# A change to a kernel

A Trainium2 kernel in raw Bass. Each change is traced through the code before it is run; then its result is given, and at the end why.

## The inputs

The reference program's inputs, by name, type and shape:

~~~text
x: float32 [8, 128, 512]
ctx_4096: float32 [8, 128, 512]
pos_BxS2: int32 [8, 128]
mask_BxSxS2_bk0: bool [8, 128, 128]
mask_Bx1x4096_ff1: float32 [8, 1, 512]
mask_BxSxS2_ik0: int32 [8, 128, 128]
L0_xattn_position_bias: float32 [32, 128, 128]
L0_xattn_ln_weight: float32 [512]
L0_xattn_w_q: float32 [4096, 512]
L0_xattn_w_k: float32 [4096, 512]
L0_xattn_w_v: float32 [4096, 512]
L0_xattn_w_out: float32 [512, 4096]
L0_ffn_W_base: float32 [512, 512]
L0_ffn_b_base: float32 [512]
L0_ffn_W_router: float32 [8, 512]
L0_ffn_b_router: float32 [8]
L0_ffn_lora_A: float32 [8, 512, 16]
L0_ffn_lora_B: float32 [8, 16, 512]
L1_xattn_Wq: float32 [64, 128]
L1_xattn_bq: float32 [64]
L1_xattn_Wk: float32 [64, 128]
L1_xattn_bk: float32 [64]
L1_xattn_Wv: float32 [64, 128]
L1_xattn_bv: float32 [64]
L1_xattn_Wo: float32 [128, 64]
L1_xattn_bo: float32 [128]
L1_ffn_weight: int8 [512, 512]
L1_ffn_weight_scales: float16 [512]
L1_ffn_bias: float16 [1, 512]
L2_xattn_Wq: float32 [512, 4096]
L2_xattn_Wk: float32 [512, 1024]
L2_xattn_Wv: float32 [512, 1024]
L2_xattn_Wo: float32 [4096, 512]
L2_ffn_w1: float32 [1376, 512]
L2_ffn_w2: float32 [1376, 512]
L2_ffn_w3: float32 [512, 1376]
L3_xattn_Wq: float32 [512, 4096]
L3_xattn_Wk: float32 [512, 1024]
L3_xattn_Wv: float32 [512, 1024]
L3_xattn_Wo: float32 [4096, 512]
L3_xattn_q_norm_w: float32 [128]
L3_xattn_k_norm_w: float32 [128]
L3_ffn_A_w: float32 [512, 512]
L3_ffn_B_w: float32 [512, 512]
L3_ffn_Wq_w: float32 [16, 512]
L3_ffn_keys: float32 [64, 16]
~~~

## The kernel

This version passes the check below. Parts that the changes do not touch are left out, as marked.

~~~python
import math
from contextlib import ExitStack
import numpy as np
import concourse.bass as bass
from concourse import mybir
F32 = mybir.dt.float32
F32R = mybir.dt.float32r
BF16 = mybir.dt.bfloat16
F16 = mybir.dt.float16
I32 = mybir.dt.int32
I8 = mybir.dt.int8
U8 = mybir.dt.uint8
# ... lines 13 to 15 left out
P = 128
NB = 8
D = 512
DC = D // P
NT = NB * P
BANK = 512
H = 32
HI, LO = 0, 1
# ... lines 24 to 33 left out
class Steps:
    def __init__(self, engine, sem, base=0):
        self.engine, self.sem, self.base, self.n = engine, sem, base, 0
    def mark(self, ins):
        ins.then_inc(self.sem, 1)
        self.n += 1
    def wait(self):
        self.engine.wait_ge(self.sem, self.base + self.n)
# ... lines 42 to 56 left out
def mm3(nc, out, lhs, rhs, first=True, last=True):
    for i, (a, b) in enumerate(PASSES):
        ins = nc.tensor.matmul(out, lhs(a), rhs(b), start=first and i == 0, stop=last and i == 2)
    return ins
def load_stage(nc, x, ident, ctx_t, x_in, ident_in, ctxt_in):
# ... lines 62 to 65 left out
    with nc.Block() as block:
        @block.sync
        def _(sp):
            sp.dma_start(raw[:, :, :], ctxt_in.rearrange("(c p) t -> p c t", p=P)).then_inc(ctx_loaded, 16)
            sp.dma_start(x[:, :, :], x_in.rearrange("b t d -> t b d")).then_inc(loaded, 16)
            sp.dma_start(ident[:, :], ident_in).then_inc(loaded, 16)
# ... lines 72 to 78 left out
        def _(dve):
            for c in range(DC):
                dve.wait_ge(hi_done, c + 1)
                nc.vector.tensor_tensor(ctx_t[:, LO, c, :], raw[:, c, :],
                                        ctx_t[:, HI, c, :].bitcast(F32), ALU.subtract).then_inc(lo_done, 1)
# ... lines 84 to 111 left out
def norm_stage(nc, name, x, ident, h_t, lnw_in=None):
# ... lines 113 to 117 left out
    h_ready, tp_ready, hi_done, lo_done, own = (st.sem(n) for n in ("h_ready", "tp_ready", "hi_done", "lo_done", "own"))
# ... lines 119 to 204 left out
        self.before = g * per + n if n or not isinstance(g, int) else g * per
        self.through = g * per + (n + 1)
        self.slot = n % 2
# ... lines 208 to 276 left out
def attention_stage(nc, plan, x, ident, ctx_t, h_t, pieces_in, mask_in=None, bias_in=None, rope_sb=None, kq_norm_in=None):
# ... lines 278 to 332 left out
    ptr = st.ps("ptr", [P, 2, BANK])
    pout = st.ps("pout", [P, 2, BANK])
    raw_loaded = [st.sem("raw_loaded0"), st.sem("raw_loaded1")]
    (split_done, a_ready, a_hi, a_used, s_ready, shift_ready, exp_done, inv_ready, norm_done,
     t_ready, t_hi, t_used, o_ready, o_hi, o_used, own, pool_set, pool_own) = (st.sem(n) for n in (
# ... lines 338 to 348 left out
    class Orders:
        def __init__(self, g=None, last=False):
            first = g is None
# ... lines 352 to 366 left out
    with nc.Block() as block:
# ... lines 368 to 397 left out
        def _(pool):
            def split_piece(key, place, steps):
# ... lines 400 to 407 left out
                pool.sem_inc(piece_seen, 1)
                steps.mark(nc.gpsimd.tensor_scalar(dst(HI), src, 1.0, 0.0, ALU.mult, ALU.add))
                steps.wait()
                nc.gpsimd.tensor_tensor(dst(LO), src, dst(HI).bitcast(F32), ALU.subtract).then_inc(split_done, 1)
# ... lines 412 to 508 left out
        def _(pe):
# ... lines 510 to 567 left out
            def transpose(j, head, t):
                pe.wait_ge(norm_done, head * 2 + (t * 2 // NS + 1))
                flat = prob[:, j % 2, :, :].rearrange("p b k -> p (b k)")
                pe.wait_ge(t_used, head * NS + (t + 1))
                for i in range(4):
                    ins = nc.tensor.transpose(ptr[:, t % 2, i * P:(i + 1) * P],
                                              flat[:, t * BANK + i * P:t * BANK + (i + 1) * P], ident[:, :])
                ins.then_inc(t_ready, 1)
            def weighed(j, head, n):
# ... lines 577 to 587 left out
                ins.then_inc(o_ready, 1)
# ... lines 589 to 624 left out
            def group(g, last):
                o = Orders(g, last)
                for j in range(hpg):
# ... lines 628 to 632 left out
                    def scores(tiles):
                        score_tiles((j + 1) % 2, kv_head, head + 1, tiles)
# ... lines 635 to 669 left out
                    if qknorm and kv_next:
                        pe.wait_ge(split_done, o.w["v", 1, 0].through)
                        for key in plan.joint_keys([("ss", j + 2)])[:-1]:
# ... lines 673 to 678 left out
                            if key == ("kt", 2):
                                parts_ready(o, ("kt", 1))
                                scores((0, 1))
                    elif qknorm and q_next:
                        query_squares(o, j + 2, count)
                    if out_now:
                        pe.wait_ge(split_done, o.w["o", j].through)
                        pe.wait_ge(o_used, (head + 1) * 2 + 2)
                        if qknorm and kv_next:
# ... lines 688 to 691 left out
                            scores((2, 3))
# ... lines 693 to 700 left out
        def _(act):
# ... lines 702 to 717 left out
            def keys_hi(o):
                for key in plan.k_keys():
                    dst = kt[:, key[1], HI, key[2] * BANK:(key[2] + 1) * BANK]
                    (rotated_hi if rope else hi)(o, key, dst)
# ... lines 722 to 750 left out
            def weight_hi(head, t):
                act.wait_ge(t_ready, head * NS + (t + 1))
                nc.scalar.activation(pt[:, t % 2, HI, :], ptr[:, t % 2, :], ACT.Copy).then_inc(t_hi, 1)
            def weighed_hi(j, head, n):
                act.wait_ge(o_ready, head * 2 + (n + 1))
# ... lines 756 to 766 left out
            else:
                keys_hi(o)
            exps(0, 0, range(NS))
            values_hi(o)
            def group(g, last):
                o = Orders(g, last)
                for j in range(hpg):
# ... lines 774 to 805 left out
                    if kv_next:
                        keys_hi(o)
# ... lines 808 to 814 left out
        def _(dve):
            def lo(o, key, dst, hi_part, scale=None):
                dve.wait_ge(a_hi, o.hi[key].through)
                src = pa[:, o.a[key].slot, :]
                if scale is None:
                    nc.vector.tensor_tensor(dst, src, hi_part.bitcast(F32), ALU.subtract).then_inc(a_used, 1)
                else:
                    nc.vector.scalar_tensor_tensor(dst, src, scale, hi_part.bitcast(F32), ALU.mult,
                                                   ALU.subtract).then_inc(a_used, 1)
            def rotate(o, key):
# ... lines 825 to 836 left out
                dve.sem_inc(a_used, 1)
            def rotated_lo(o, key, dst, hi_part):
                tile = key[2] + (2 if key[0] == "k" else 0)
                dve.wait_ge(rot_hi, o.rot[key].through)
                nc.vector.tensor_tensor(dst, rot[:, tile, 0, :], hi_part.bitcast(F32), ALU.subtract).then_inc(rot_lo, 1)
            def query_lo(o, head, half):
                if rope:
                    rotate(o, ("q", head, half))
                else:
                    cols = slice(half * BANK, (half + 1) * BANK)
                    lo(o, ("q", head, half), qt[:, head % 2, LO, cols], qt[:, head % 2, HI, cols])
            def rotated_query_lo(o, head, half):
                cols = slice(half * BANK, (half + 1) * BANK)
                rotated_lo(o, ("q", head, half), qt[:, head % 2, LO, cols], qt[:, head % 2, HI, cols])
            def keys_lo(o):
                if rope:
                    for key in plan.k_keys():
                        rotate(o, key)
                for key in plan.k_keys():
                    cols = slice(key[2] * BANK, (key[2] + 1) * BANK)
                    (rotated_lo if rope else lo)(o, key, kt[:, key[1], LO, cols], kt[:, key[1], HI, cols])
            def joint_lo(o, key, steps):
                n = key[1]
                if key[0] == "kt":
                    cols = slice(n * BANK, (n + 1) * BANK)
                    lo(o, key, kt[:, 0, LO, cols], kt[:, 0, HI, cols], kw[:, :])
# ... lines 863 to 866 left out
                nc.vector.tensor_tensor(v[:, LO, 2 * n:2 * n + 2, :], src[:, :, 1, :],
                                        v[:, HI, 2 * n:2 * n + 2, :].bitcast(F32), ALU.subtract).then_inc(a_used, 1)
# ... lines 869 to 872 left out
            def norm_keys(o, t):
                dve.wait_ge(rs_ready, o.ms["kn", t].through)
                nc.vector.tensor_tensor(kn[:, t % 2, :, :], kn[:, t % 2, :, :],
                                        krs[:, t, :, None].broadcast_to([P, 4, P]), ALU.mult).then_inc(kn_ready, 1)
            def values_lo(o):
                for key in plan.v_keys():
                    blocks = slice(key[1] * plan.v_per, (key[1] + 1) * plan.v_per)
                    lo(o, key, v[:, LO, blocks, :].rearrange("p b n -> p (b n)"),
# ... lines 881 to 905 left out
            def inverse(slot, head, steps, halves=(0, 1)):
                if NS == 4:
                    for half in halves:
                        bs = slice(half * 4, half * 4 + 4)
                        dve.wait_ge(exp_done, head * NS + 2 * (half + 1))
                        nc.vector.reciprocal(inv[:, slot, bs], total[:, slot, bs]).then_inc(inv_ready, 1)
                    return
                dve.wait_ge(exp_done, head + 1)
                if not biased:
                    nc.vector.reciprocal(inv[:, slot, :], total[:, slot, :]).then_inc(inv_ready, 1)
                    return
                steps.mark(nc.vector.reciprocal(inv[:, slot, :], total[:, slot, :]))
                steps.wait()
                nc.vector.tensor_tensor(inv[:, slot, :], inv[:, slot, :], valid[:, slot, :], ALU.mult).then_inc(inv_ready, 1)
            def weight_lo(head, t):
                dve.wait_ge(t_hi, head * NS + (t + 1))
                nc.vector.tensor_tensor(pt[:, t % 2, LO, :], ptr[:, t % 2, :], pt[:, t % 2, HI, :].bitcast(F32),
                                        ALU.subtract).then_inc(t_used, 1)
            def weighed_lo(j, head, n):
                dve.wait_ge(o_hi, head * 2 + (n + 1))
                cols = slice(n * BANK, (n + 1) * BANK)
                nc.vector.tensor_tensor(ot[:, j % plan.out_every, LO, cols], pout[:, n, :],
                                        ot[:, j % plan.out_every, HI, cols].bitcast(F32),
                                        ALU.subtract).then_inc(o_used, 1)
# ... lines 930 to 934 left out
            def query_scale(o, head):
# ... lines 936 to 940 left out
                dve.sem_inc(a_used, 1)
            NORMED_AFTER = {("kv", 2): 0, ("kv", 4): 1, ("kv", 6): 2, ("kt", 2): 3}
            dve.sem_inc(t_used, 2)
            dve.sem_inc(o_used, 2)
# ... lines 945 to 947 left out
            steps = Steps(dve, own)
# ... lines 949 to 961 left out
            else:
                keys_lo(o)
# ... lines 964 to 968 left out
            def group(g, last):
                o = Orders(g, last)
                steps = Steps(dve, own, g * own_group + own_first)
                for j in range(hpg):
# ... lines 973 to 1012 left out
                    else:
                        weighed_lo(j, head, 1)
                        if kv_next:
                            if rope:
                                rotated_query_lo(o, j + 2, 0)
                            keys_lo(o)
# ... lines 1019 to 1048 left out
def rope_stage(nc, cos, sin, pos_in, iota_in, tables_in):
# ... lines 1050 to 1058 left out
    loaded, own, split_done, hot_ready, made, copied = (
        st.sem(n) for n in ("loaded", "own", "split_done", "hot_ready", "made", "copied"))
    with nc.Block() as block:
        @block.sync
        def _(sp):
            sp.dma_start(pos_i[:, :], pos_in.rearrange("(o b) t -> o (b t)", o=1).broadcast_to([P, NT])
# ... lines 1065 to 1069 left out
        def _(dve):
            steps = Steps(dve, own)
# ... lines 1072 to 1080 left out
            nc.vector.tensor_tensor(pair[:, LO, :, :, :], tab[:, :, :, :], pair[:, HI, :, :, :].bitcast(F32),
                                    ALU.subtract).then_inc(split_done, 1)
# ... lines 1083 to 1092 left out
        def _(pe):
            pe.wait_ge(split_done, 1)
            pe.wait_ge(hot_ready, DC)
            for w in range(2):
                for half in range(2):
                    for c in range(DC):
                        for part in (HI, LO):
                            ins = nc.tensor.matmul(acc[:, w, half, :], pair[:, part, c, w, :],
                                                   hot[:, c, half * BANK:(half + 1) * BANK],
                                                   start=c == 0 and part == HI, stop=c == DC - 1 and part == LO)
# ... lines 1103 to 1105 left out
def ffn0_stage(nc, x, ident, h_t, base_in, side_in, lora_b_in, b_base_in, b_router_in):
# ... lines 1107 to 1129 left out
    (loaded, loaded_side, side_split, base_split, side_ready, side_used, own, gate_ready, tr_ready, tr_hi, tr_lo,
     out_ready, out_used, ranked) = (st.sem(n) for n in (
         "loaded", "loaded_side", "side_split", "base_split", "side_ready", "side_used", "own", "gate_ready",
         "tr_ready", "tr_hi", "tr_lo", "out_ready", "out_used", "ranked"))
    with nc.Block() as block:
        @block.sync
        def _(sp):
            sp.dma_start(raw_side[:, :, :], side_in.rearrange("(c p) n -> p c n", p=P)).then_inc(loaded_side, 16)
            sp.dma_start(b_router[:, :], b_router_in.rearrange("(o n) -> o n", o=1).broadcast_to([P, E0])
# ... lines 1139 to 1141 left out
            sp.dma_start(b_base[:, :], b_base_in.rearrange("(o n) -> o n", o=1).broadcast_to([P, D])).then_inc(loaded, 16)
        @block.gpsimd
        def _(pool):
# ... lines 1145 to 1150 left out
            nc.gpsimd.tensor_tensor(base[:, LO, :, :], raw[:, :, :], base[:, HI, :, :].bitcast(F32),
                                    ALU.subtract).then_inc(base_split, 1)
            nc.gpsimd.tensor_tensor(lora_b[:, LO, :], raw_b[:, :], lora_b[:, HI, :].bitcast(F32),
                                    ALU.subtract).then_inc(base_split, 1)
        @block.tensor
        def _(pe):
# ... lines 1157 to 1165 left out
            for b in range(NB):
# ... lines 1167 to 1171 left out
                if b % 4 == 0:
                    pe.wait_ge(gate_ready, 1)
                    for i in range(4):
                        ins = nc.tensor.transpose(p_tr[:, b // 4, i * P:(i + 1) * P], low[:, b + i, :], ident[:, :])
# ... lines 1176 to 1180 left out
        def _(act):
            for t in range(2):
                act.wait_ge(tr_ready, t + 1)
                nc.scalar.activation(gated[:, HI, 4 * t:4 * t + 4, :].rearrange("p b n -> p (b n)"), p_tr[:, t, :],
                                     ACT.Copy).then_inc(tr_hi, 1)
        @block.vector
        def _(dve):
            steps = Steps(dve, own)
# ... lines 1189 to 1191 left out
            nc.vector.tensor_tensor(side[:, LO, :, :], raw_side[:, :, :], side[:, HI, :, :].bitcast(F32),
                                    ALU.subtract).then_inc(side_split, 1)
# ... lines 1194 to 1206 left out
            ranks = rank[:, None, :].broadcast_to([P, NB, E0])
# ... lines 1208 to 1215 left out
            steps.mark(nc.vector.tensor_tensor(sup[:, :, :], ranks, count[:, :, None].broadcast_to([P, NB, E0]), ALU.is_equal))
            steps.mark(nc.vector.reciprocal(rcount[:, :], count[:, :]))
# ... lines 1218 to 1224 left out
            steps.mark(nc.vector.tensor_tensor(z[:, :, :], z[:, :, :], tau[:, :, None].broadcast_to([P, NB, E0]), ALU.subtract))
# ... lines 1226 to 1230 left out
            gate = z[:, :, :].rearrange("p b e -> p (b e)")[:, :, None].broadcast_to([P, NB * E0, R0])
# ... lines 1232 to 1235 left out
            for t in range(2):
                dve.wait_ge(tr_hi, t + 1)
                dst = gated[:, LO, 4 * t:4 * t + 4, :].rearrange("p b n -> p (b n)")
                hi = gated[:, HI, 4 * t:4 * t + 4, :].rearrange("p b n -> p (b n)")
                nc.vector.tensor_tensor(dst, p_tr[:, t, :], hi.bitcast(F32), ALU.subtract).then_inc(tr_lo, 1)
# ... lines 1241 to 1246 left out
DK = 64
PH = 8
DH = DK // PH
ROWS = 32
VC = 10
def norm_natural_stage(nc, name, x, h):
    st = Stage(nc, name)
    norm = Norm(st)
    own, done = st.sem("own"), st.sem("done")
    with nc.Block() as block:
# ... lines 1257 to 1261 left out
        def _(dve):
            norm.stats_on_vector(nc, Steps(dve, own), x)
# ... lines 1264 to 1268 left out
def patch_attention_stage(nc, x, h, ident, ctx_in, mask_in, wqk_in, wv_in, wo_in, bqk_in, flag_in, bv_in, bo_in):
    st = Stage(nc, "a1")
    NP = D // P
# ... lines 1272 to 1288 left out
    v32 = st.sb("v32", [P, NP, DK])
    vp = st.sb("vp", [P, 2, 2, NP, PH, VC], F32R)
    top = st.sb("top", [P, 2, PH])
    e = st.sb("e", [P, 2, PH, P])
    ep = st.sb("ep", [P, 2, 2, 4, P], F32R)
    rs = st.sb("rs", [P, PH])
    o32 = st.sb("o32", [P, 2, DK])
# ... lines 1296 to 1300 left out
    ptr = st.ps("ptr", [P, 2, BANK])
    pov = st.ps("pov", [P, BANK])
    pot = st.ps("pot", [P, BANK])
    names = ("w_loaded w_split own split_hi split pj_ready pj_used q_hi k_ready kd_hi kd_lo v_ready vp_hi vp_ready "
             "mask_ready sc_ready sc_used e_ready exp_done tr_ready tr_hi tr_used pv_ready o_ready o_seen ot_ready "
             "ot_copied g_ready g_hi g_lo y_ready y_used x_done zeros_set pool_own kd_part mask_seen").split()
    (w_loaded, w_split, own, split_hi, split, pj_ready, pj_used, q_hi, k_ready, kd_hi, kd_lo, v_ready, vp_hi, vp_ready,
     mask_ready, sc_ready, sc_used, e_ready, exp_done, tr_ready, tr_hi, tr_used, pv_ready, o_ready, o_seen, ot_ready,
     ot_copied, g_ready, g_hi, g_lo, y_ready, y_used, x_done, zeros_set, pool_own, kd_part, mask_seen) = (st.sem(n) for n in names)
    loaded = [st.sem("loaded0"), st.sem("loaded1")]
    mask_again = [st.sem("mask_again0"), st.sem("mask_again1")]
    INV = 1.0 / math.sqrt(DH)
    PJ = 5
    LAST = NB * NP - 1
    def wait(engine, sem, value):
        if not (isinstance(value, int) and value <= 0):
            engine.wait_ge(sem, value)
    def body(engine, patch):
        with engine.Fori(0, NB // 2 - 1) as g:
            for slot in range(2):
                for s in range(NP):
                    patch(g * 2 + slot, slot, s, True, True)
        for slot in range(2):
            for s in range(NP):
                patch(NB - 2 + slot, slot, s, slot == 0, False)
    def rows(i):
        return slice(ROWS * i, ROWS * (i + 1))
    def slots(slot, s, ahead):
        return (slot + (s + ahead) // NP) % 2, (s + ahead) % NP
    with nc.Block() as block:
        @block.sync
        def _(sp):
# ... lines 1333 to 1339 left out
            sp.dma_start(bv[:, :], bv_in.rearrange("(o n) -> o n", o=1).broadcast_to([P, DK])).then_inc(w_loaded, 16)
            def load_mask(b, slot, sem):
                sp.dma_start(mask[:, slot, :], mask_in[bass.ds(b, 1), :].broadcast_to([P, D])).then_inc(sem, 16)
# ... lines 1343 to 1357 left out
                load_mask(b, b % 2, mask_again[b % 2])
        @block.gpsimd
        def _(pool):
            nc.gpsimd.memset(kd[:, :, :, :, :, :].bitcast(F32), 0.0).then_inc(zeros_set, 1)
            nc.gpsimd.memset(vp[:, :, HI, :, :, DH:VC].bitcast(F32), 1.0).then_inc(zeros_set, 1)
            nc.gpsimd.memset(vp[:, :, LO, :, :, DH:VC].bitcast(F32), 0.0).then_inc(zeros_set, 1)
            def masks(b, slot, turn):
                pool.wait_ge(loaded[slot], turn * 32)
                wait(pool, k_ready, b)
                pool.sem_inc(mask_seen, 1)
# ... lines 1368 to 1373 stand in the diff
                                        ALU.mult).then_inc(mask_ready, 1)
            def keys_lo(n, pslot, bslot, s):
                pool.wait_ge(kd_hi, n + 1)
                for i in range(4):
                    nc.gpsimd.tensor_tensor(
                        kd[rows(i), pslot, LO, :, i, :], k32[rows(i), bslot, :, s * P:(s + 1) * P],
                        kd[rows(i), pslot, HI, :, i, :].bitcast(F32), ALU.subtract).then_inc(kd_part, 1)
                    pool.wait_ge(kd_part, n * 4 + (i + 1))
                pool.sem_inc(kd_lo, 1)
            def values_lo(b, slot):
                pool.wait_ge(vp_hi, b + 1)
                nc.gpsimd.tensor_tensor(
                    vp[:, slot, LO, :, :, 0:DH].rearrange("p s h d -> p (s h) d"),
                    v32[:, :, :].rearrange("p s (h d) -> p (s h) d", d=DH),
                    vp[:, slot, HI, :, :, 0:DH].rearrange("p s h d -> p (s h) d").bitcast(F32),
                    ALU.subtract).then_inc(vp_ready, 1)
            pool.wait_ge(w_loaded, 7 * 16)
            masks(0, 0, 1)
# ... lines 1392 to 1402 stand in the diff
                for slot in range(2):
                    for s in range(NP):
                        patch(g * 2 + slot, slot, s, True)
                    masks(g * 2 + (slot + 2), slot, g + 2)
            for slot in range(2):
                for s in range(NP):
                    patch(NB - 2 + slot, slot, s, slot == 0)
        @block.tensor
        def _(pe):
            def project(b, slot, tiles):
                for i in tiles:
                    if i == 0:
                        pe.wait_ge(split, b * 2 + 2)
                    wait(pe, pj_used, b * PJ + (i - 1 if i else 0))
                    if i < 4:
                        t = (i + 2) % 4
                        mm3(nc, pj[:, i % 2, :], lambda p: w[:, p, t * P:(t + 1) * P], lambda p: hp[:, p, :]
                            ).then_inc(pj_ready, 1)
                        continue
                    for s in range(NP):
                        ins = mm3(nc, pj[:, 0, s * DK:(s + 1) * DK], lambda p: cp[:, p, s * P:(s + 1) * P],
                                  lambda p: w[:, p, 4 * P:])
                    ins.then_inc(pj_ready, 1)
            def scores(n, pslot, bslot, s):
                pe.wait_ge(kd_lo, n + 1)
                for t in range(2):
# ... lines 1429 to 1449 stand in the diff
                for t in range(2):
                    pe.wait_ge(tr_used, n * 2 + (t + 3))
                    for i in range(4):
                        head = 4 * t + i
# ... lines 1454 to 1459 stand in the diff
                pe.sem_inc(o_seen, 1)
                ins = nc.tensor.transpose(pot[0:DK, s * P:(s + 1) * P], o32[:, s % 2, :], ident[:, :])
                if s == NP - 1:
                    ins.then_inc(ot_ready, 1)
            pe.wait_ge(w_split, 2)
            pe.wait_ge(zeros_set, 3)
# ... lines 1466 to 1471 stand in the diff
                if b >= 2:
                    pe.wait_ge(y_used, b - 1)
                mm3(nc, pj[:, b % 2, :], lambda p: wo[:, p, :], lambda p: gp[:, b % 2, p, :]).then_inc(y_ready, 1)
        @block.scalar
        def _(act):
            def split_his(b, slot):
                wait(act, pj_ready, b * PJ)
                nc.scalar.activation(hp[:, HI, :], h[:, bass.ds(b, 1), :].rearrange("p o n -> p (o n)"),
                                     ACT.Copy).then_inc(split_hi, 1)
                nc.scalar.activation(cp[:, HI, :], ctx[:, slot, :], ACT.Copy).then_inc(split_hi, 1)
            def queries_hi(b, slot):
                for t in range(2):
                    act.wait_ge(pj_ready, b * PJ + (t + 3))
                    nc.scalar.activation(qp[:, slot, HI, t, :], pj[:, t, :], ACT.Identity, bias=bqk[:, t:t + 1]).then_inc(q_hi, 1)
            def keys_hi(n, pslot, bslot, s, b):
                act.wait_ge(k_ready, b + 1)
                wait(act, sc_ready, n * 2 - 2)
                for i in range(4):
                    ins = nc.scalar.activation(kd[rows(i), pslot, HI, :, i, :], k32[rows(i), bslot, :, s * P:(s + 1) * P],
                                               ACT.Copy)
                ins.then_inc(kd_hi, 1)
            def values_hi(b, slot):
                act.wait_ge(v_ready, b + 1)
                nc.scalar.activation(vp[:, slot, HI, :, :, 0:DH].rearrange("p s h d -> p (s h) d"),
                                     v32[:, :, :].rearrange("p s (h d) -> p (s h) d", d=DH), ACT.Copy).then_inc(vp_hi, 1)
            def exp(n, pslot):
# ... lines 1498 to 1517 stand in the diff
                        split_his(b + 2, slot)
                    act.wait_ge(ot_ready, b + 1)
                    nc.scalar.activation(o_all[:, bass.ds(b, 1), :].rearrange("p o n -> p (o n)"), pot[0:DK, :],
                                         ACT.Copy).then_inc(ot_copied, 1)
            load_turn = [1]
            act.wait_ge(zeros_set, 3)
            act.wait_ge(loaded[0], 32)
            split_his(0, 0)
            act.wait_ge(w_split, 2)
            keys_hi(0, 0, 0, 0, 0)
            keys_hi(1, 1, 0, 1, 0)
# ... lines 1529 to 1534 stand in the diff
                load_turn[0] = g + 2
                for slot in range(2):
                    for s in range(NP):
                        patch(g * 2 + slot, slot, s, True, True)
            for slot in range(2):
                for s in range(NP):
                    patch(NB - 2 + slot, slot, s, slot == 0, False)
            act.wait_ge(ot_copied, NB + 1)
            for b in range(NB):
                nc.scalar.activation(o_all[:, b, :], o_all[:, b, :], ACT.Gelu).then_inc(g_ready, 1)
# ... lines 1545 to 1549 left out
        def _(dve):
            dve.sem_inc(tr_used, 2)
            dve.sem_inc(o_ready, 1)
            dve.sem_inc(ot_copied, 1)
            steps = Steps(dve, own)
# ... lines 1555 to 1559 left out
            nc.vector.tensor_tensor(w[:, LO, :], raw_w[:, :], w[:, HI, :].bitcast(F32), ALU.subtract).then_inc(w_split, 1)
            nc.vector.tensor_tensor(wo[:, LO, :], raw_o[:, :], wo[:, HI, :].bitcast(F32), ALU.subtract).then_inc(w_split, 1)
            def split_los(b, slot):
                for i, (dst, src) in enumerate(((hp, h[:, bass.ds(b, 1), :].rearrange("p o n -> p (o n)")), (cp, ctx[:, slot, :]))):
                    dve.wait_ge(split_hi, b * 2 + (i + 1))
                    nc.vector.tensor_tensor(dst[:, LO, :], src, dst[:, HI, :].bitcast(F32), ALU.subtract).then_inc(split, 1)
            def keys(b, slot, steps):
                dve.wait_ge(mask_ready, b + 1)
                wait(dve, kd_lo, b * NP - NP)
                for t in range(2):
                    dve.wait_ge(pj_ready, b * PJ + (t + 1))
                    ins = nc.vector.scalar_tensor_tensor(k32[:, slot, t, :], pj[:, t, :], bqk[:, 2 + t:3 + t], keep[:, :],
                                                         ALU.add, ALU.mult)
                    ins.then_inc(pj_used, 1)
                dve.wait_ge(pj_used, b * PJ + 2)
                nc.vector.tensor_tensor(k32[:, slot, :, :], k32[:, slot, :, :], gone[:, None, :].broadcast_to([P, 2, D]),
                                        ALU.add).then_inc(k_ready, 1)
            def queries_lo(b, slot):
                for t in range(2):
                    dve.wait_ge(q_hi, b * 2 + (t + 1))
                    nc.vector.scalar_tensor_tensor(qp[:, slot, LO, t, :], pj[:, t, :], bqk[:, t:t + 1],
                                                   qp[:, slot, HI, t, :].bitcast(F32), ALU.add, ALU.subtract).then_inc(pj_used, 1)
            def values(b):
                dve.wait_ge(pj_ready, b * PJ + 5)
                wait(dve, vp_ready, b)
                vt = pj[:, 0, 0:NP * DK].rearrange("p (s n) -> p s n", n=DK)
                nc.vector.tensor_tensor(v32[:, :, :], vt, bv[:, None, :].broadcast_to([P, NP, DK]), ALU.add).then_inc(v_ready, 1)
                dve.wait_ge(v_ready, b + 1)
                dve.sem_inc(pj_used, 1)
            def shifted(n, pslot, steps):
                for t in range(2):
                    dve.wait_ge(sc_ready, n * 2 + (t + 1))
                    ins = nc.vector.reduce_max(top[:, pslot, 4 * t:4 * t + 4],
                                               psc[:, t, :].rearrange("p (i j) -> p i j", j=P), AX.X)
                steps.mark(ins)
                steps.wait()
                for t in range(2):
                    nc.vector.tensor_tensor(e[:, pslot, 4 * t:4 * t + 4, :],
                                            psc[:, t, :].rearrange("p (i j) -> p i j", j=P),
                                            top[:, pslot, 4 * t:4 * t + 4, None].broadcast_to([P, 4, P]),
# ... lines 1600 to 1635 stand in the diff
            for b in range(NB):
                dve.wait_ge(g_hi, b + 1)
                nc.vector.tensor_tensor(gp[:, b % 2, LO, :], o_all[:, b, :], gp[:, b % 2, HI, :].bitcast(F32),
                                        ALU.subtract).then_inc(g_lo, 1)
                dve.wait_ge(y_ready, b + 1)
                dve.wait_ge(mask_again[b % 2], (b // 2 + 1) * 16)
                if b > 0:
                    dve.wait_ge(x_done, b)
                nc.vector.scalar_tensor_tensor(y[:, :], pj[:, b % 2, :], bo[:, 0:1], mask[:, b % 2, :],
                                               ALU.add, ALU.mult).then_inc(y_used, 1)
# ... lines 1646 to 1650 left out
def ffn1_stage(nc, x, h, ident_bf, weight_in, scales_in, bias_in):
# ... lines 1652 to 1666 left out
    (loaded, w_ready, own, q_ready, tp_ready, qt_ready, acc_ready, y_ready, x_done) = (st.sem(n) for n in (
        "loaded", "w_ready", "own", "q_ready", "tp_ready", "qt_ready", "acc_ready", "y_ready", "x_done"))
    with nc.Block() as block:
        @block.sync
        def _(sp):
            sp.dma_start(words[:, :, :], weight_in.rearrange("(c p) n -> p c n", p=P)).then_inc(loaded, 16)
            sp.dma_start(ws[:, :], scales_in.rearrange("(o n) -> o n", o=1).broadcast_to([P, D])).then_inc(loaded, 16)
            sp.dma_start(bias[:, :], bias_in.broadcast_to([P, D])).then_inc(loaded, 16)
# ... lines 1675 to 1686 left out
            def transposes(b):
                pe.wait_ge(q_ready, b + 1)
                if b >= 2:
                    pe.wait_ge(qt_ready, b - 1)
                for c in range(DC):
                    ins = nc.tensor.transpose(tp[:, b % 2, c * P:(c + 1) * P], q[:, b, c * P:(c + 1) * P], ident_bf[:, :])
                ins.then_inc(tp_ready, 1)
# ... lines 1694 to 1705 left out
        def _(dve):
            steps = Steps(dve, own)
# ... lines 1708 to 1712 left out
            steps.mark(nc.vector.reciprocal(inv[:, :], scale[:, :]))
            steps.wait()
            for b in range(NB):
                steps.mark(nc.vector.tensor_scalar(step[:, b % 2, :], h[:, b, :], inv[:, b:b + 1], ROUND, ALU.mult, ALU.add))
                steps.wait()
                steps.mark(nc.vector.tensor_scalar(step[:, b % 2, :], step[:, b % 2, :], ROUND, 127.0, ALU.subtract, ALU.min))
# ... lines 1719 to 1733 left out
def nf4_stage(nc, flat_in, rounded):
# ... lines 1735 to 1755 left out
    own, v_ready, t_ready, t_used, done, shifts_set = (
        st.sem(n) for n in ("own", "v_ready", "t_ready", "t_used", "done", "shifts_set"))
    NT_ = len(terms)
    with nc.Block() as block:
# ... lines 1760 to 1793 left out
        def _(dve):
            dve.sem_inc(t_used, 4)
            def piece(n, slot, turn, wait_store, after_first=True):
                steps = Steps(dve, own, n * 5)
# ... lines 1798 to 1808 left out
                steps.mark(nc.vector.reciprocal(inv[:, :], empty[:, :]))
                steps.wait()
                nc.vector.tensor_tensor(vb, wb, inv[:, :, None].broadcast_to([P, blocks, NF4_BLOCK]),
# ... lines 1812 to 1829 left out
                nc.vector.tensor_tensor(res[:, slot, :].rearrange("p (b i) -> p b i", i=NF4_BLOCK), vb,
                                        top[:, :, None].broadcast_to([P, blocks, NF4_BLOCK]), ALU.mult).then_inc(done, 1)
# ... lines 1832 to 1837 left out
def ffn2_stage(nc, x, ident, h_t, rounded):
# ... lines 1839 to 1849 left out
    ptr = st.ps("ptr", [P, 2, BANK])
# ... lines 1851 to 1853 left out
    (tr_ready, tr_hi, tr_used, g_ready, silu_done, a_done, g_used, a_hi, a_lo, d_ready, d_used, own) = (
        st.sem(n) for n in ("tr_ready", "tr_hi", "tr_used", "g_ready", "silu_done", "a_done", "g_used",
                            "a_hi", "a_lo", "d_ready", "d_used", "own"))
    turns = [(n, min(n * P, NH2 - P)) for n in range(HC2)]
    with nc.Block() as block:
# ... lines 1859 to 1871 left out
        def _(pe):
# ... lines 1873 to 1881 left out
            for n, start in turns:
                pe.wait_ge(loaded[n % 2], (n // 2 + 1) * 48)
                for which in range(3):
                    k = 3 * n + which
                    if k >= 2:
                        pe.wait_ge(tr_used, k - 1)
                    for c in range(DC):
                        src = rows[:, n % 2, which, c * P:(c + 1) * P] if which < 2 else cols[:, n % 2, c, :]
                        ins = nc.tensor.transpose(ptr[:, k % 2, c * P:(c + 1) * P], src, ident[:, :])
# ... lines 1891 to 1893 left out
                for half in range(2):
# ... lines 1895 to 1897 left out
                    pe.wait_ge(tr_used, 3 * n + 2)
# ... lines 1899 to 1909 left out
        def _(act):
            for n, start in turns:
                for which in range(3):
# ... lines 1913 to 1918 left out
                    nc.scalar.activation(tr_dst(n, which, HI), ptr[:, k % 2, :], ACT.Copy).then_inc(tr_hi, 1)
# ... lines 1920 to 1931 left out
        def _(dve):
# ... lines 1933 to 1939 left out
            for n, start in turns:
                for which in range(3):
                    k = 3 * n + which
                    dve.wait_ge(tr_hi, k + 1)
                    ins = nc.vector.tensor_tensor(tr_dst(n, which, LO), ptr[:, k % 2, :],
                                                  tr_dst(n, which, HI).bitcast(F32), ALU.subtract)
                    if which == 2 and n == HC2 - 1:
                        for part in (HI, LO):
                            ins.then_inc(own, 1)
                            dve.wait_ge(own, part + 1)
                            ins = nc.vector.memset(w3t[0:P - REST, n % 2, part, :].bitcast(F32), 0.0)
                    ins.then_inc(tr_used, 1)
                if n > 0:
                    down(n - 1)
                for half in range(2):
# ... lines 1955 to 1960 left out
                    dve.sem_inc(g_used, 1)
                    dve.wait_ge(a_hi, k + 1)
                    cols_ = slice(half * BANK, (half + 1) * BANK)
                    nc.vector.tensor_tensor(a[:, n % 2, LO, cols_], a32[:, half, :], a[:, n % 2, HI, cols_].bitcast(F32),
                                            ALU.subtract).then_inc(a_lo, 1)
# ... lines 1966 to 1970 left out
def ffn3_stage(nc, x, ident, h_t, a_in, b_in, router_in, keys_in):
# ... lines 1972 to 1992 left out
    ptr = st.ps("ptr", [P, 2, BANK])
    po = st.ps("po", [P, 2, BANK])
    (small_loaded, a_loaded, b_loaded, own, small_split, a_split, b_split, q_ready, q_hi, q_lo, s_ready, shift_ready,
     exp_done, z_ready, z_used, tr_ready, tr_hi, tr_used, o_ready, x_done) = (st.sem(n) for n in (
         "small_loaded", "a_loaded", "b_loaded", "own", "small_split", "a_split", "b_split", "q_ready", "q_hi", "q_lo",
         "s_ready", "shift_ready", "exp_done", "z_ready", "z_used", "tr_ready", "tr_hi", "tr_used", "o_ready", "x_done"))
    with nc.Block() as block:
# ... lines 2000 to 2007 left out
        def _(pool):
            for i, (w, loaded, split) in enumerate(((wa, a_loaded, a_split), (wb, b_loaded, b_split))):
# ... lines 2010 to 2012 left out
                nc.gpsimd.tensor_tensor(w[:, LO, :, :], raw[:, i, :, :], w[:, HI, :, :].bitcast(F32),
                                        ALU.subtract).then_inc(split, 1)
        @block.tensor
        def _(pe):
# ... lines 2017 to 2038 left out
            for b in range(NB):
                pe.wait_ge(z_used, b + 1)
                if b >= 2:
                    pe.wait_ge(tr_used, b - 1)
                for c in range(DC):
                    ins = nc.tensor.transpose(ptr[:, b % 2, c * P:(c + 1) * P], zg[:, b % 2, c * P:(c + 1) * P], ident[:, :])
# ... lines 2045 to 2049 left out
                pe.wait_ge(tr_used, b + 1)
# ... lines 2051 to 2055 left out
                ins.then_inc(o_ready, 1)
        @block.scalar
        def _(act):
# ... lines 2059 to 2064 left out
            for b in range(NB):
                act.wait_ge(tr_ready, b + 1)
                if b >= 2:
                    act.wait_ge(o_ready, b - 1)
                nc.scalar.activation(zt[:, b % 2, HI, :, :].rearrange("p c t -> p (c t)"), ptr[:, b % 2, :],
                                     ACT.Copy).then_inc(tr_hi, 1)
        @block.vector
        def _(dve):
            steps = Steps(dve, own)
# ... lines 2074 to 2077 left out
            nc.vector.tensor_tensor(router[:, LO, :, :], raw_r[:, :, :], router[:, HI, :, :].bitcast(F32),
                                    ALU.subtract).then_inc(small_split, 1)
            nc.vector.tensor_tensor(keys[:, LO, :], raw_k[:, :], keys[:, HI, :].bitcast(F32), ALU.subtract).then_inc(small_split, 1)
            for half in range(2):
                dve.wait_ge(q_hi, half + 1)
                cols = slice(half * BANK, (half + 1) * BANK)
                nc.vector.tensor_tensor(q[:, LO, cols], pq[0:RD3, :], q[:, HI, cols].bitcast(F32), ALU.subtract).then_inc(q_lo, 1)
# ... lines 2085 to 2102 left out
            dve.sem_inc(shift_ready, 1)
# ... lines 2104 to 2110 left out
            steps.mark(nc.vector.reciprocal(inv[:, :], total[:, :]))
            steps.wait()
            steps.mark(nc.vector.tensor_tensor(s[:, :, :], s[:, :, :], inv[:, :, None].broadcast_to([P, NB, E3]), ALU.mult))
            steps.wait()
            def gated(b):
# ... lines 2116 to 2118 left out
                nc.vector.tensor_tensor(zg[:, b % 2, :].rearrange("p (e r) -> p e r", r=R3),
                                        pz[:, b % 2, :].rearrange("p (e r) -> p e r", r=R3),
                                        s[:, b, :, None].broadcast_to([P, E3, R3]), ALU.mult).then_inc(z_used, 1)
            gated(0)
            gated(1)
            for b in range(NB):
                dve.wait_ge(tr_hi, b + 1)
                nc.vector.tensor_tensor(zt[:, b % 2, LO, :, :].rearrange("p c t -> p (c t)"), ptr[:, b % 2, :],
                                        zt[:, b % 2, HI, :, :].rearrange("p c t -> p (c t)").bitcast(F32),
                                        ALU.subtract).then_inc(tr_used, 1)
                if b + 2 < NB:
                    gated(b + 2)
                dve.wait_ge(o_ready, b + 1)
# ... lines 2132 to 2166 left out
def program(nc, ins, out):
    rounded = nc.dram_tensor("nf4_rounded", (NF4_PIECES, P, NF4_COLS), F32, kind="Internal").ap()
    rounded_rows = rounded.rearrange("a p n -> (a p n)").rearrange("(r c) -> r c", c=D)
    with ExitStack() as ctx:
# ... lines 2171 to 2173 left out
        ident = sb("ident", [P, P])
        nf4_stage(nc, ins["nf4"], rounded)
        ctx_t = sb("ctx_t", [P, 2, DC, NT], F32R)
        load_stage(nc, x, ident, ctx_t, ins["x"], ins["ident"], ins["ctxt"])
        with nc.sbuf_tensor("h_t0", [P, 2, DC, NT], F32R) as h_t:
            norm_stage(nc, "n0", x, ident, h_t, ins["ln_w"])
            attention_stage(nc, PLAN0, x, ident, ctx_t, h_t, ins["a0_w"], ins["mask_bool"], ins["pos_bias"])
            norm_stage(nc, "n1", x, ident, h_t)
            ffn0_stage(nc, x, ident, h_t, ins["w_base"], ins["f0_side"], ins["lora_b"], ins["b_base"], ins["b_router"])
        with nc.sbuf_tensor("h_nat", [P, NB, D], F32) as h:
            norm_natural_stage(nc, "n2", x, h)
            patch_attention_stage(nc, x, h, ident, ins["ctx"], ins["mask_f"], ins["a1_wqk"], ins["a1_wv"], ins["a1_wo"],
                                  ins["a1_bqk"], ins["a1_flag"], ins["a1_bv"], ins["a1_bo"])
            norm_natural_stage(nc, "n3", x, h)
            with nc.sbuf_tensor("ident_bf", [P, P], BF16) as ident_bf:
                made = Stage(nc, "ib")
                done = made.sem("done")
                with nc.Block() as block:
                    @block.vector
                    def _(dve):
                        nc.vector.tensor_copy(ident_bf[:, :], ident[:, :]).then_inc(done, 1)
# ... lines 2195 to 2197 left out
        with nc.sbuf_tensor("h_t1", [P, 2, DC, NT], F32R) as h_t:
            with nc.sbuf_tensor("cos", [P, NT], F32) as cos, nc.sbuf_tensor("sin", [P, NT], F32) as sin:
                rope_stage(nc, cos, sin, ins["pos"], ins["iota"], ins["rope"])
                norm_stage(nc, "n4", x, ident, h_t)
                attention_stage(nc, PLAN2, x, ident, ctx_t, h_t, ins["a2_w"], ins["mask_i"], rope_sb=(cos, sin))
            norm_stage(nc, "n5", x, ident, h_t)
            ffn2_stage(nc, x, ident, h_t, rounded_rows)
            norm_stage(nc, "n6", x, ident, h_t)
            attention_stage(nc, PLAN3, x, ident, ctx_t, h_t, ins["a3_w"], kq_norm_in=ins["a3_norm"])
            norm_stage(nc, "n7", x, ident, h_t)
            ffn3_stage(nc, x, ident, h_t, ins["f3_a"], ins["f3_b"], ins["f3_router"], ins["f3_keys"])
        store_stage(nc, x, out)
def host_layout(i):
    c = np.ascontiguousarray
    def spread(w):
        out = np.zeros((w.shape[1], 2, 4, ROWS), w.dtype)
        out[:, :, :, :DH] = w.T.reshape(w.shape[1], 2, 4, DH)
        return out.reshape(w.shape[1], 2 * P)
    flag = np.zeros((4, ROWS), np.float32)
    flag[:, DH] = 1
    bqk = np.concatenate([spread(i["L1_xattn_bq"][:, None]), spread(i["L1_xattn_bk"][:, None])], 1)
    lora_a = i["L0_ffn_lora_A"].transpose(1, 0, 2).reshape(D, E0 * R0)
    return {
        "x": i["x"], "ctx": i["ctx_4096"], "ctxt": c(i["ctx_4096"].reshape(NT, D).T), "ident": np.eye(P, dtype=np.float32),
# ... lines 2222 to 2243 left out
    arrays, ins = {}, {}
    for name, a in host_layout({k: np.asarray(v) for k, v in inputs.items()}).items():
        arrays[f"in_{name}"] = np.ascontiguousarray(a)
        ins[name] = nc.dram_tensor(f"in_{name}", a.shape, mybir.dt.from_np(a.dtype), kind="ExternalInput").ap()
# ... lines 2248 to 2250 left out
~~~

## The check

Each version is built for the chip and then run in the instruction-level simulator with its race detector on. The run must end, and the outputs must be finite and agree with the reference within bounds. A version can fail by a data race, a semaphore race, a deadlock, NaN or inf, wrong values, a read of memory that it has not written, or a refusal by the build. The simulator fills memory that was never written with NaN and refuses most reads of bytes that still belong to an earlier tile.

## Change 1, to the kernel above

~~~diff
--- before.py
+++ after.py
@@ -1368,6 +1368,7 @@
                 steps = Steps(pool, pool_own, b * 2)
                 steps.mark(nc.gpsimd.tensor_scalar(keep[:, :], mask[:, slot, :], 0.0, 1.0, ALU.is_gt, ALU.mult))
                 steps.wait()
+                pool.sem_inc(mask_seen, 1)
                 steps.mark(nc.gpsimd.tensor_scalar(gone[:, :], keep[:, :], 0.0, NEG, ALU.is_equal, ALU.mult))
                 steps.wait()
                 nc.gpsimd.tensor_tensor(gone[:, :], gone[:, :], flag[:, 0:1].broadcast_to([P, D]),
@@ -1392,11 +1393,12 @@
             keys_lo(0, 0, 0, 0)
             keys_lo(1, 1, 0, 1)
             values_lo(0, 0)
+            keys_lo(2, 0, 0, 2)
             masks(1, 1, 1)
             def patch(b, slot, s, has1):
-                if has1 or s + 2 < NP:
-                    bslot, ahead = slots(slot, s, 2)
-                    keys_lo(b * NP + (s + 2), s % 2, bslot, ahead)
+                if has1 or s + 3 < NP:
+                    bslot, ahead = slots(slot, s, 3)
+                    keys_lo(b * NP + (s + 3), (s + 1) % 2, bslot, ahead)
                 if s == 2 and has1:
                     values_lo(b + 1, 1 - slot)
             with pool.Fori(0, NB // 2 - 1) as g:
@@ -1429,21 +1431,20 @@
                     wait(pe, sc_used, n * 2 + (t - 1))
                     mm3(nc, psc[:, t, :], lambda p: qp[:, bslot, p, t, s * P:(s + 1) * P],
                         lambda p: kd[:, pslot, p, t, :, :].rearrange("p i j -> p (i j)")).then_inc(sc_ready, 1)
-            def patch(b, slot, s, has1, has2):
-                n = b * NP + s
-                if has1 or s + 1 < NP:
-                    bslot, ahead = slots(slot, s, 1)
-                    if ahead == 0:
-                        pe.wait_ge(pj_used, b * PJ + (PJ + 4))
-                    scores(n + 1, (s + 1) % 2, bslot, ahead)
+            def transposes(n, pslot):
                 pe.wait_ge(exp_done, n + 1)
                 for t in range(2):
                     pe.wait_ge(tr_used, n * 2 + (t + 1))
                     for i in range(4):
-                        ins = nc.tensor.transpose(ptr[:, t, i * P:(i + 1) * P], e[:, s % 2, 4 * t + i, :], ident[:, :])
+                        ins = nc.tensor.transpose(ptr[:, t, i * P:(i + 1) * P], e[:, pslot, 4 * t + i, :], ident[:, :])
                     ins.then_inc(tr_ready, 1)
-                if has1 and s < 3:
-                    project(b + 1, 1 - slot, ((0, 1), (2, 3), (4,))[s])
+            def patch(b, slot, s, has1, has2):
+                n = b * NP + s
+                if has1 or s + 2 < NP:
+                    bslot, ahead = slots(slot, s, 2)
+                    if ahead == 0:
+                        pe.wait_ge(pj_used, b * PJ + (PJ + 4))
+                    scores(n + 2, s % 2, bslot, ahead)
                 if s == 0:
                     pe.wait_ge(vp_ready, b + 1)
                 pe.wait_ge(o_ready, n + 1)
@@ -1454,6 +1455,10 @@
                         ins = mm3(nc, pov[:, head * VC:(head + 1) * VC], lambda p: ep[:, p, t, i, :],
                                   lambda p: vp[:, slot, p, s, head, :])
                 ins.then_inc(pv_ready, 1)
+                if has1 and s < 3:
+                    project(b + 1, 1 - slot, ((0, 1), (2, 3), (4,))[s])
+                if has1 or s + 1 < NP:
+                    transposes(n + 1, (s + 1) % 2)
                 if s == 0:
                     pe.wait_ge(ot_copied, b + 1)
                 pe.wait_ge(o_ready, n + 2)
@@ -1466,6 +1471,8 @@
             project(0, 0, range(PJ))
             pe.wait_ge(pj_used, 4)
             scores(0, 0, 0, 0)
+            scores(1, 1, 0, 1)
+            transposes(0, 0)
             body(pe, patch)
             for b in range(NB):
                 pe.wait_ge(g_lo, b + 1)
@@ -1498,20 +1505,23 @@
                 act.wait_ge(e_ready, n + 1)
                 sl = e[:, pslot, :, :].rearrange("p h j -> p (h j)")
                 nc.scalar.activation(sl, sl, ACT.Exp, scale=INV).then_inc(exp_done, 1)
-            def patch(b, slot, s, has1, has2):
-                n = b * NP + s
+            def weights_hi(n):
                 for t in range(2):
                     act.wait_ge(tr_ready, n * 2 + (t + 1))
                     nc.scalar.activation(ep[:, HI, t, :, :].rearrange("p i j -> p (i j)"), ptr[:, t, :], ACT.Copy).then_inc(tr_hi, 1)
-                if has1 or s + 1 < NP:
-                    exp(n + 1, (s + 1) % 2)
+            def patch(b, slot, s, has1, has2):
+                n = b * NP + s
+                if has1 or s + 3 < NP:
+                    bslot, ahead = slots(slot, s, 3)
+                    keys_hi(n + 3, (s + 1) % 2, bslot, ahead, b + (s + 3) // NP)
                 if has1 or s + 2 < NP:
-                    bslot, ahead = slots(slot, s, 2)
-                    keys_hi(n + 2, s % 2, bslot, ahead, b + (s + 2) // NP)
+                    exp(n + 2, s % 2)
                 if has1 and s == 1:
                     queries_hi(b + 1, 1 - slot)
                 if has1 and s == 2:
                     values_hi(b + 1, 1 - slot)
+                if has1 or s + 1 < NP:
+                    weights_hi(n + 1)
                 if s == 3:
                     if has2:
                         act.wait_ge(loaded[slot], load_turn[0] * 32)
@@ -1529,6 +1539,9 @@
             queries_hi(0, 0)
             values_hi(0, 0)
             exp(0, 0)
+            keys_hi(2, 0, 0, 2, 0)
+            exp(1, 1)
+            weights_hi(0)
             act.wait_ge(loaded[1], 32)
             split_his(1, 1)
             with act.Fori(0, NB // 2 - 1) as g:
@@ -1600,36 +1613,41 @@
                                             ALU.subtract).then_inc(sc_used, 1)
                 dve.wait_ge(sc_used, n * 2 + 2)
                 dve.sem_inc(e_ready, 1)
+            def weights_lo(n):
+                for t in range(2):
+                    dve.wait_ge(tr_hi, n * 2 + (t + 1))
+                    nc.vector.tensor_tensor(ep[:, LO, t, :, :].rearrange("p i j -> p (i j)"), ptr[:, t, :],
+                                            ep[:, HI, t, :, :].rearrange("p i j -> p (i j)").bitcast(F32),
+                                            ALU.subtract).then_inc(tr_used, 1)
             split_los(0, 0)
             keys(0, 0, steps)
             queries_lo(0, 0)
             values(0)
             shifted(0, 0, steps)
+            shifted(1, 1, steps)
+            weights_lo(0)
             split_los(1, 1)
             first = steps.n
             PER = 2 * NP
             def patch(b, slot, s, has1, has2):
                 n = b * NP + s
                 steps = Steps(dve, own, b * PER + (first + 2 * s))
-                if has1 or s + 1 < NP:
-                    shifted(n + 1, (s + 1) % 2, steps)
-                for t in range(2):
-                    dve.wait_ge(tr_hi, n * 2 + (t + 1))
-                    nc.vector.tensor_tensor(ep[:, LO, t, :, :].rearrange("p i j -> p (i j)"), ptr[:, t, :],
-                                            ep[:, HI, t, :, :].rearrange("p i j -> p (i j)").bitcast(F32),
-                                            ALU.subtract).then_inc(tr_used, 1)
+                if has1 or s + 2 < NP:
+                    shifted(n + 2, s % 2, steps)
+                dve.wait_ge(pv_ready, n + 1)
+                ov = pov[:, 0:PH * VC].rearrange("p (h c) -> p h c", c=VC)
+                steps.mark(nc.vector.reciprocal(rs[:, :], ov[:, :, DH]))
+                steps.wait()
+                nc.vector.tensor_tensor(o32[:, s % 2, :].rearrange("p (h d) -> p h d", d=DH), ov[:, :, 0:DH],
+                                        rs[:, :, None].broadcast_to([P, PH, DH]), ALU.mult).then_inc(o_ready, 1)
                 if has1 and s == 0:
                     keys(b + 1, 1 - slot, steps)
                 if has1 and s == 1:
                     queries_lo(b + 1, 1 - slot)
                 if has1 and s == 2:
                     values(b + 1)
-                dve.wait_ge(pv_ready, n + 1)
-                ov = pov[:, 0:PH * VC].rearrange("p (h c) -> p h c", c=VC)
-                steps.mark(nc.vector.reciprocal(rs[:, :], ov[:, :, DH]))
-                steps.wait()
-                nc.vector.tensor_tensor(o32[:, s % 2, :].rearrange("p (h d) -> p h d", d=DH), ov[:, :, 0:DH],
-                                        rs[:, :, None].broadcast_to([P, PH, DH]), ALU.mult).then_inc(o_ready, 1)
+                if has1 or s + 1 < NP:
+                    weights_lo(n + 1)
                 if has2 and s == 3:
                     split_los(b + 2, slot)
             body(dve, patch)
~~~

### Trace

1. Hunks in order.
 - Pool `masks`: a second `pool.sem_inc(mask_seen, 1)` after `keep` is made.
 - Pool lookahead: `keys_lo(2, 0, 0, 2)` moves into the prologue, and each patch does keys n+3 instead of n+2 (`kd`, `k32`, `kd_lo`).
 - PE: `transposes` becomes a function. A patch is now scores n+2, weighed values n, projection, transposes n+1, output transpose (`psc`, `kd`, `e`, `ptr`, `ep`, `pov`, `pj`). The prologue gains scores 1 and transposes 0.
 - Act: `weights_hi` is split out. A patch is keys n+3, exp n+2, queries or values, weights n+1. The prologue gains keys 2, exp 1 and weights 0.
 - DVE: `weights_lo` is split out. A patch is `shifted(n + 2)`, the reciprocal and `o32`, the keys/queries/values work, `weights_lo(n + 1)`. The prologue gains `shifted(1, 1, steps)` and `weights_lo(0)`.

2. `mask_seen`. Each `masks` call now adds 2 instead of 1. No printed line waits on it; the sync lines that could are left out. A wait there could pass one mask early. The printed lines cannot show whether another wait still holds the reload, so this stays an open risk.

3. Prologue, looking for a cycle. Pool does `keys_lo` 0 and 1, `values_lo(0, 0)`, then keys 2, which needs `kd_hi` 3. Act's `keys_hi(2, ...)` waits `k_ready` 1 and `sc_ready` 2*2-2 = 2, which is both halves of scores 0. It follows exp 0, which needs `e_ready` 1 from `shifted(0, ...)`. PE's scores 0 need `kd_lo` 1, and scores 1 need `kd_lo` 2 and `sc_used` 1, 2. All of these come earlier on their engines. Transposes 0 need `exp_done` 1 and `tr_used` 1, 2, met by the initial 2. `masks(1, 1, 1)` now follows keys 2, but its product is first needed by `keys(1)` in DVE's patch 0. The prologue drains.

4. Does the longer lookahead overwrite `kd` while PE reads it? Keys n+3 use slot (s+1)%2, last read by scores n+1. Act waits `sc_ready` 2(n+3)-2 = 2n+4, exactly scores n+1 with t = 1. The low part waits `kd_hi` n+4, behind that. For n = 5 this is `sc_ready` 14 = 2*6+2. The slot is free.

5. Is `e[:, s % 2]` free when `shifted(n + 2)` writes it? Its reader is transposes n. DVE has run `weights_lo(n)` one patch earlier, waiting `tr_hi` 2n+2, which follows `tr_ready` 2n+2. That closes the reuse. For `psc`, scores n+2 wait `sc_used` 2n+3+t, and `shifted(n + 1)` gives exactly that.

6. `ep` has one buffer. Weights n+1 overwrite it after `tr_ready` 2n+3 and 2n+4, from transposes that PE issues after the value matmuls of n. The Trainium skill's TensorE page states that matmuls start and complete in program order, so those reads are over. `ptr` is guarded by `tr_used` 2n+3+t, delivered by `weights_lo(n)`. `pov` is guarded by `o_ready` n+1.

7. Projection in a middle batch, b = 2. At s = 0, PE projects tiles 0 and 1 after the value matmuls, and DVE's `keys(3)` consumes them after `o32`. At s = 1, tiles 2 and 3 need `pj_used` 16 and 17, given by those keys. `queries_lo`, behind `queries_hi`, raises it to 19. At s = 2, PE scores with ahead == 0 wait `pj_used` 2*5+9 = 19, then tile 4 waits 18. `keys_hi` for the next batch's patch 0 now comes at s = 1 and waits `k_ready` 4, done at s = 0. `values(3)` at s = 2 makes 20. No cycle here.

8. `vp` and `k32`. `values_hi` of b+1 follows `v_ready` from projection 4, which PE issues after all value matmuls of b-1, so the slot is free. `k32[1 - slot]` waits `kd_lo` 4b, meaning all keys of b-1 are split. `masks(b + 2)` waits `k_ready` b+2, so `keep` and `gone` are consumed first.

9. Now the counting semaphore `own` on DVE. The patch builds `steps = Steps(dve, own, b * PER + (first + 2 * s))` with PER = 8. `wait` is `wait_ge(self.sem, self.base + self.n)`. Marks in a patch are one in `shifted` (`steps.mark(ins)`) and one for the reciprocal. `keys` takes `steps` but marks nothing on it. `first = steps.n` is read after `shifted(0)` and `shifted(1)`, so the extra prologue mark is included. Patch 0: base first, marks bring first+1 and first+2. Patch 1: base first+2. Batch 3, s = 2: base first+28, ending at first+30. The formula fits wherever two marks occur.

10. Does it fit the last batch, b = 7, where has1 is False? Base for s is first+56+2s.
 - s = 0: s+2 = 2 < 4, two marks, `own` = first+58.
 - s = 1: s+2 = 3 < 4, two marks, `own` = first+60.
 - s = 2: s+2 = 4, so `shifted` is skipped. Base is first+60, the reciprocal makes first+61 and the wait asks for first+61. It passes, one short of the next base.
 - s = 3: `shifted` is skipped again. Base is first+62. The reciprocal is the only mark, raising `own` to first+62, while `steps.wait()` asks for first+62+1 = first+63.

11. Did the old condition avoid this? With `s + 1 < NP`, only s = 3 skipped `shifted`. It entered at first+62 with base first+62, its reciprocal gave first+63, and the wait for first+63 passed. The new condition removes a second mark, at s = 2, and the base still advances by 2. So the shortage is created by this change.

12. Can anything else supply the missing increment? Pool counts on `pool_own`. The printed PE, Act and Pool lines do not increment `own`, and later DVE lines sit behind the stuck wait. The tensor op giving `o_ready` 33 for n = 31 never issues. PE then stays at `pe.wait_ge(o_ready, n + 2)` = 33, `ot_ready` never reaches 8, and Act stays at `act.wait_ge(ot_ready, b + 1)`.

13. Weighing. The traced buffer reuses close by waits. The doubled `mask_seen` may let a reload come early, through unprinted waits, and is only possible. The shortage in `own` holds on every schedule: DVE waits for first+63 with first+62 reached, in the last patch of the patch-attention stage. The forecast is a hang there.

Verdict before the run: it deadlocks (chance of passing: 4 in 100).

### Result

The version deadlocked.

~~~text
DeadlockException: Deadlock detected!
simulate(): machine quiescent with 14 timeline(s) still parked — deadlock:
  The program has branches, so an instruction said to be still to come may never run.
  Core 0: DVE is stuck at I-5709 (TensorTensor, kernel.py:1641): a1_own (Sem102) is 67 and must be >= 68. Everything found on this core that adds to it has run; DVE I-5707 (Reciprocal, kernel.py:1639) is the last in program order.
  Core 0: PE is stuck at I-4688 (EventSemaphore, just before kernel.p
~~~

## Trying a fix

Step 10 found this fault. `a1_own` at 67 is first+62 and the 68 asked for is first+63, so `first` is 5. The stuck TensorTensor follows the last patch's Reciprocal. The repair must lower that patch's base by the one skipped mark.

~~~diff
--- before.py
+++ after.py
@@ -1632,5 +1632,6 @@
             def patch(b, slot, s, has1, has2):
                 n = b * NP + s
-                steps = Steps(dve, own, b * PER + (first + 2 * s))
+                skipped = 0 if has1 or s < 3 else 1
+                steps = Steps(dve, own, b * PER + (first + 2 * s - skipped))
                 if has1 or s + 2 < NP:
                     shifted(n + 2, s % 2, steps)
~~~

In the last batch, s = 2 ends at first+61. The base for s = 3 becomes first+61, its reciprocal gives first+62, and the wait asks for first+62. Every other patch keeps its base, and two marks still precede each next one. The hang hid the output tail, so the doubled `mask_seen` could still let a mask reload race through left-out sync waits. The earlier run showed no such report, which makes passing likely. Chance of passing: 84 in 100.

The patched version passed the check.

The run confirms the lowered base: the last patch no longer hangs, and the check ends clean, though no chip ran this version. The patch cures the fault and gives up no overlap or part of the change. The forecast's "two marks still precede each next one" is false for the last patch: s = 2 of b = 7 makes one mark. Its "must lower that patch's base" is too strict: one more increment of `own` after the wait at s = 2 of b = 7 would also have matched the formula. Its doubt about `mask_seen` rested on left-out sync waits, and no run tested that hunk alone.

## Why change 1 failed

A base computed by formula holds only if the marks made before it equal what the formula counts; the rule comes from the code of `Steps` and `wait_ge`. Before the change the guard `s + 1 < NP` skipped `shifted` in the last patch alone, and no later patch inherited a short count. A chip would hang too (not run): the Trainium skill's page on debugging hangs lists unsatisfiable semaphore waits as a cause.

The trace in hindsight. Steps 10 and 11 decided it, and both hold: they count b = 7 by hand and compare the old guard with the new one. Step 12's PE wait fits the parked EventSemaphore, likely the same one.

Step 2 rested on left-out lines: no printed line waits on `mask_seen`. The patched version keeps the doubled `pool.sem_inc(mask_seen, 1)` and passed, which settles the doubt for the simulator only, not for a chip. The reuses closed in steps 4 to 8 likewise stand in the patched version. Step 12's claim about other engines covered printed lines only; the message adds that everything found that increments `a1_own` has run.

To carry over. When a change alters the trips in which a guarded call with a step mark runs, as a longer lookahead does in the last trips, recount the semaphore through those trips and the ones after them, against any base computed by a fixed formula such as `first + 2 * s`.
